# A change to a kernel

A Trainium2 kernel in Tile for eight cores. Each change is traced through the code before it is run; then its result is given, and at the end why.

## The inputs

From the reference program:

~~~python
kernel_name = 'mk_audio_tower_d1_tok_audfeat768_r4_43c7cb'
~~~

The reference program's inputs, by name, type and shape, before any split over the cores:

~~~text
x: bfloat16 [64, 256, 192]
L0_tok_gamma: bfloat16 [192]
L0_tok_beta: bfloat16 [192]
L0_tok_w: bfloat16 [192]
L0_tok_b: bfloat16 [1]
L0_attn_w_key: bfloat16 [512, 192]
L0_attn_w_value: bfloat16 [512, 192]
L0_attn_w_query: bfloat16 [512, 192]
L0_attn_w_gate: bfloat16 [8, 192]
L0_attn_w_out: bfloat16 [192, 512]
L0_ffn_gate_w: bfloat16 [192, 16]
L0_ffn_gate_b: bfloat16 [16]
L0_ffn_bias: bfloat16 [16]
L0_ffn_Wu: bfloat16 [16, 192, 128]
L0_ffn_bu: bfloat16 [16, 128]
L0_ffn_Wg: bfloat16 [16, 192, 128]
L0_ffn_bg: bfloat16 [16, 128]
L0_ffn_Wd: bfloat16 [16, 128, 192]
L0_ffn_bd: bfloat16 [16, 192]
L0_ffn_sWu: bfloat16 [192, 128]
L0_ffn_sbu: bfloat16 [128]
L0_ffn_sWg: bfloat16 [192, 128]
L0_ffn_sbg: bfloat16 [128]
L0_ffn_sWd: bfloat16 [128, 192]
L0_ffn_sbd: bfloat16 [192]
~~~

## The kernel

This version passes the check below.

~~~python
import contextlib
import ml_dtypes
import numpy as np
import concourse.bass as bass
import concourse.tile as tile
from concourse import mybir
F32 = mybir.dt.float32
I32 = mybir.dt.int32
BF = mybir.dt.bfloat16
ALU = mybir.AluOpType
ACTF = mybir.ActivationFunctionType
AX = mybir.AxisListType
PE = mybir.EngineType.PE
SP = mybir.EngineType.SP
DVE = mybir.EngineType.DVE
ACT = mybir.EngineType.Activation
POOL = mybir.EngineType.Pool
NB, D, S = 8, 192, 179
NH, E, HID = 8, 16, 128
DECAY = 0.95
EPS = 1e-5
TINY = -1e-30
NC_ = 6
QC = 4 * S
LAST = S - 160
TN = [128] * 5 + [4 * LAST]
NG = 6
HALF = 7
def input_shard_spec():
    return {}
def _consts():
    p = np.arange(128)
    s = p % 32
    t32 = np.tile(np.arange(32), 4)
    t19 = np.tile(np.arange(LAST), 4)
    hi = np.zeros((128, D))
    hi[np.arange(64), 128 + np.arange(64)] = 1
    hi[64 + np.arange(64), np.arange(64)] = 1
    mask = np.zeros((128, 204))
    mask[:, :128] = np.where(t32[None, :] > s[:, None], DECAY ** t32[None, :], 0.0)
    mask[:, 128:] = np.where(t19[None, :] > s[:, None], DECAY ** t19[None, :], 0.0)
    j = np.arange(256)
    thr = [np.where(j[None, :] < (128 * t + p)[:, None], TINY, 0.0) for t in range(2)]
    hb = [("eye", np.eye(128)), ("thr0", thr[0]), ("thr1", thr[1]),
          ("iota", np.broadcast_to(np.arange(D)[None, :], (128, D)))]
    h2 = [("ihi", hi), ("d32", np.broadcast_to(DECAY ** t32[None, :], (128, 128))),
          ("d19", np.broadcast_to(DECAY ** t19[None, :], (128, 4 * LAST)))]
    f = [("mask", mask), ("cg", np.stack([DECAY ** (-0.5 * (32.0 * c + s + 1.0)) for c in range(NC_)], 1))]
    out = []
    for group, dt in ((hb, ml_dtypes.bfloat16), (h2, ml_dtypes.bfloat16), (f, np.float32)):
        off, cols = {}, 0
        for name, a in group:
            off[name] = (cols, cols + a.shape[1])
            cols += a.shape[1]
        out.append((np.concatenate([a for _, a in group], 1).astype(dt), off))
    code = np.ascontiguousarray(np.broadcast_to((15 - np.arange(E, dtype=np.int32))[None, :], (128, E)))
    return out, code
def kernel(tc: tile.TileContext, ins: dict, outs: list) -> None:
    nc = tc.nc
    V = nc.vector
    A = nc.scalar
    G = nc.gpsimd
    T = nc.tensor
    out = outs[0][:, :, :]
    ins = {k: v[tuple(slice(None) for _ in v.shape)] for k, v in ins.items()}
    x = ins["x"]
    ((c1, o1), (c2, o2), (c3, o3)), code = _consts()
    c1_d = nc.inline_tensor(c1, name="c1_d")
    c2_d = nc.inline_tensor(c2, name="c2_d")
    c3_d = nc.inline_tensor(c3, name="c3_d")
    code_d = nc.inline_tensor(code, name="code_d")
    wt_d = nc.dram_tensor("wt_d", [NG, E, 256], BF)
    with contextlib.ExitStack() as es:
        P1 = es.enter_context(tc.sbuf_pool(name="p1", bufs=1))
        W2 = es.enter_context(tc.sbuf_pool(name="w2", bufs=2))
        W3 = es.enter_context(tc.sbuf_pool(name="w3", bufs=3))
        W6 = es.enter_context(tc.sbuf_pool(name="w6", bufs=12))
        W4 = es.enter_context(tc.sbuf_pool(name="w4", bufs=4))
        PS = es.enter_context(tc.psum_pool(name="ps", bufs=1))
        def ps(tag, bufs, shape=(128, 512), dt=F32):
            return PS.tile(list(shape), dt, tag=tag, bufs=bufs, name=tag)
        def misc(shape=(128, 512), dt=F32):
            return ps("misc", 2, shape, dt)
        def ubank(shape=(128, 512), dt=F32):
            return ps("u", 2, shape, dt)
        def gbank(shape=(128, 512), dt=F32):
            return ps("g", 2, shape, dt)
        def ybank(shape=(128, 2, D), dt=F32):
            return ps("y", 2, shape, dt)
        x0 = P1.tile([128, 1, 2, 2 * D], BF, name="x0")
        xs = P1.tile([128, NB, 2, 2 * D], BF, name="xs")
        k1 = P1.tile([128, c1.shape[1]], BF, name="k1")
        k2 = P1.tile([128, c2.shape[1]], BF, name="k2")
        k3 = P1.tile([128, c3.shape[1]], F32, name="k3")
        cod = P1.tile([128, E], I32, name="cod")
        C1 = lambda n: k1[:, o1[n][0]:o1[n][1]]
        C2 = lambda n: k2[:, o2[n][0]:o2[n][1]]
        C3 = lambda n: k3[:, o3[n][0]:o3[n][1]]
        eye = C1("eye")
        gb_ = P1.tile([128, 3, D], BF, name="gb_")
        tb = P1.tile([128, 1], BF, name="tb")
        wk = P1.tile([128, 4, 256], BF, name="wk")
        wv = P1.tile([128, 4, 256], BF, name="wv")
        wq = P1.tile([128, 4, D], BF, name="wq")
        wo = P1.tile([128, 2, 512], BF, name="wo")
        wgr = P1.tile([8, 256], BF, name="wgr")
        NE = E + 1
        wul = P1.tile([128, NE, HID], BF, name="wul")
        wgl = P1.tile([128, NE, HID], BF, name="wgl")
        whi = P1.tile([128, NE, HID], BF, name="whi")
        wd = P1.tile([128, NE, D], BF, name="wd")
        brow = P1.tile([64, HID], BF, name="brow")
        bdt = P1.tile([128, D], BF, name="bdt")
        gwl = P1.tile([128, 2, E], BF, name="gwl")
        gbb = P1.tile([128, 2, E], BF, name="gbb")
        gbr = P1.tile([1, E], BF, name="gbr")
        ones = P1.tile([1, 128], BF, name="ones")
        wz = P1.tile([128, 256], BF, name="wz")
        mhalf = P1.tile([128, 2], F32, name="mhalf")
        dmy = P1.tile([128, 1], F32, name="dmy")
        lnT0 = P1.tile([128, 2, D], BF, name="lnT0")
        KV = P1.tile([128, NC_, 2, 2, 256], BF, name="KV")
        order = es.enter_context(contextlib.ExitStack())
        order.enter_context(tc.manual_schedule(engines={PE, DVE, ACT, POOL, SP}))
        V.memset(dmy[:], 0.0)
        V.memset(wgr[:], 0.0)
        V.memset(bdt[:], 0.0)
        V.memset(gwl[:], 0.0)
        V.memset(brow[:], 0.0)
        V.memset(ones[:], 1.0)
        V.memset(lnT0[:, :, S:D], 0.0)
        G.memset(wz[:], 0.0)
        G.memset(mhalf[:], -0.5)
        G.memset(wk[:, :, D:256], 0.0)
        G.memset(wv[:, :, D:256], 0.0)
        G.memset(KV[:, :, :, 0, D:256], 0.0)
        def bcast(nm, n=D):
            return ins[nm].unsqueeze(0).to_broadcast([128, n])
        q = nc.sync
        a_ = nc.scalar
        a_.dma_start(out=x0[:, 0, :, D:2 * D], in_=x[0].rearrange("(t p) d -> p t d", t=2))
        a_.dma_start(out=gb_[:, 0], in_=bcast("L0_tok_gamma"))
        a_.dma_start(out=gb_[:, 1], in_=bcast("L0_tok_w"))
        a_.dma_start(out=gb_[:, 2], in_=bcast("L0_tok_beta"))
        a_.dma_start(out=tb[:], in_=bcast("L0_tok_b", 1))
        A.activation(out=dmy[:], in_=dmy[:], func=ACTF.Silu)
        q.dma_start(out=k1[:], in_=c1_d[:, :])
        pid = nc.sync.partition_id()
        def load_x(b):
            q.dma_start(out=xs[:, b:b + 2, :, D:2 * D].rearrange("p b t d -> p (b t) d"),
                        in_=x[bass.ds(pid * NB + b, 2)].rearrange("b (t p) d -> p (b t) d", t=2))
        q.dma_start(out=wgr[:, 0:D], in_=ins["L0_attn_w_gate"][:, :])
        load_x(0)
        q.dma_start(out=wk[:, :, 0:D], in_=ins["L0_attn_w_key"].rearrange("(a p) d -> p a d", p=128))
        q.dma_start(out=wv[:, :, 0:D], in_=ins["L0_attn_w_value"].rearrange("(a p) d -> p a d", p=128))
        load_x(2)
        q.dma_start(out=wq[:], in_=ins["L0_attn_w_query"].rearrange("(a p) d -> p a d", p=128))
        q.dma_start(out=wo[:, 0], in_=ins["L0_attn_w_out"][0:128])
        q.dma_start(out=wo[0:64, 1], in_=ins["L0_attn_w_out"][128:192])
        q.dma_start(out=k3[:], in_=c3_d[:, :])
        q.dma_start(out=k2[:], in_=c2_d[:, :])
        load_x(4)
        load_x(6)
        q.dma_start(out=gwl[:, 0], in_=ins["L0_ffn_gate_w"][0:128])
        q.dma_start(out=gwl[0:64, 1], in_=ins["L0_ffn_gate_w"][128:192])
        q.dma_start(out=gbr[:], in_=ins["L0_ffn_gate_b"].unsqueeze(0))
        q.dma_start(out=gbb[:, 1], in_=bcast("L0_ffn_bias", E))
        q.dma_start(out=cod[:], in_=code_d[:, :])
        q.dma_start(out=brow[0:16], in_=ins["L0_ffn_bu"][:, :])
        q.dma_start(out=brow[16:17], in_=ins["L0_ffn_sbu"].unsqueeze(0))
        q.dma_start(out=brow[32:48], in_=ins["L0_ffn_bg"][:, :])
        q.dma_start(out=brow[48:49], in_=ins["L0_ffn_sbg"].unsqueeze(0))
        q.dma_start(out=bdt[0:16], in_=ins["L0_ffn_bd"][:, :])
        q.dma_start(out=bdt[16:17], in_=ins["L0_ffn_sbd"].unsqueeze(0))
        q.dma_start(out=wul[:, E], in_=ins["L0_ffn_sWu"][0:128])
        q.dma_start(out=wgl[:, E], in_=ins["L0_ffn_sWg"][0:128])
        q.dma_start(out=whi[0:64, E], in_=ins["L0_ffn_sWu"][128:192])
        q.dma_start(out=whi[64:128, E], in_=ins["L0_ffn_sWg"][128:192])
        q.dma_start(out=wd[:, E], in_=ins["L0_ffn_sWd"][:, :])
        for e0, e1 in ((0, 3), (3, E)):
            q.dma_start(out=wul[:, e0:e1], in_=ins["L0_ffn_Wu"][e0:e1, 0:128].rearrange("e d h -> d e h"))
            q.dma_start(out=wgl[:, e0:e1], in_=ins["L0_ffn_Wg"][e0:e1, 0:128].rearrange("e d h -> d e h"))
            q.dma_start(out=whi[0:64, e0:e1], in_=ins["L0_ffn_Wu"][e0:e1, 128:192].rearrange("e d h -> d e h"))
            q.dma_start(out=whi[64:128, e0:e1], in_=ins["L0_ffn_Wg"][e0:e1, 128:192].rearrange("e d h -> d e h"))
            q.dma_start(out=wd[:, e0:e1], in_=ins["L0_ffn_Wd"][e0:e1].rearrange("e h d -> h e d"))
        gw = P1.tile([128, D], F32, name="gw")
        cst = P1.tile([128, 1], F32, name="cst")
        junk0 = P1.tile([128, D], F32, name="junk0")
        eyef = P1.tile([128, 128], F32, name="eyef")
        def lnpart(xt, b, t):
            return xt[:, b, t, 0:D]
        def xpart(xt, b, t):
            return xt[:, b, t, D:2 * D]
        def blk3(xt, b, t, k):
            return xt[:, b, t, 128 * k:128 * k + 128]
        class Stats:
            def __init__(self, xt, b0, nb, nm):
                n2 = nb * 2
                self.xt, self.b0, self.nm = xt, b0, nm
                self.st = P1.tile([128, n2, 6], F32, name=nm + "st")
                self.mv = P1.tile([128, n2, 2], F32, name=nm + "mv")
                self.dc = P1.tile([128, n2], F32, name=nm + "dc")
                self.rs = P1.tile([128, n2], F32, name=nm + "rs")
                self.nmr = P1.tile([128, n2], F32, name=nm + "nmr")
                self.s1 = P1.tile([128, n2], F32, name=nm + "s1")
                self.sc = P1.tile([128, n2], F32, name=nm + "sc")
                self.rk = P1.tile([128, n2], F32, name=nm + "rk")
                self.oh = P1.tile([128, nb, 2, D], BF, name=nm + "oh")
                self.sb = {}
            def bn(self, b):
                for t in range(2):
                    V.bn_stats(out=self.st[:, 2 * b + t], in_=xpart(self.xt, self.b0 + b, t))
            def ag(self, b):
                c2 = slice(2 * b, 2 * b + 2)
                for t in range(2):
                    V.bn_aggr(out=self.mv[:, 2 * b + t], in_=self.st[:, 2 * b + t])
                V.tensor_scalar(out=self.rs[:, c2], in0=self.mv[:, c2, 1], scalar1=EPS, scalar2=None, op0=ALU.add)
                G.tensor_tensor(out=self.rs[:, c2], in0=self.rs[:, c2], in1=mhalf[:], op=ALU.pow)
            def dots(self, b, eng):
                for t in range(2):
                    i = 2 * b + t
                    j = W2.tile([128, D], BF, name="junk")
                    eng.scalar_tensor_tensor(out=j[:], in0=xpart(self.xt, self.b0 + b, t), scalar=self.mv[:, i, 0:1],
                                             in1=gw[:], op0=ALU.subtract, op1=ALU.mult, accum_out=self.dc[:, i:i + 1])
            def score(self, b):
                c2 = slice(2 * b, 2 * b + 2)
                V.tensor_tensor(out=self.s1[:, c2], in0=self.dc[:, c2], in1=self.rs[:, c2], op=ALU.mult)
                V.scalar_tensor_tensor(out=self.nmr[:, c2], in0=self.mv[:, c2, 0], scalar=-1.0, in1=self.rs[:, c2],
                                       op0=ALU.mult, op1=ALU.mult)
                V.tensor_scalar(out=self.sc[:, c2], in0=self.s1[:, c2], scalar1=cst[:], scalar2=None, op0=ALU.add)
            def pe(self, b):
                sb = self.sb[b] = misc((128, 256))
                for t in range(2):
                    i = b * 2 + t
                    T.matmul(sb[:, t * 128:(t + 1) * 128], lhsT=self.sc[:, i:i + 1].to_broadcast([128, 128]),
                             rhs=eyef[:], start=(t == 0), stop=True, skip_group_check=True)
            def ln(self, b, eng=None):
                for t in range(2):
                    i = b * 2 + t
                    o_, i_ = lnpart(self.xt, self.b0 + b, t), xpart(self.xt, self.b0 + b, t)
                    if eng is None:
                        A.activation(out=o_, in_=i_, func=ACTF.Identity, scale=self.rs[:, i:i + 1],
                                     bias=self.nmr[:, i:i + 1])
                    else:
                        eng.tensor_scalar(out=o_, in0=i_, scalar1=self.rs[:, i:i + 1], scalar2=self.nmr[:, i:i + 1],
                                          op0=ALU.mult, op1=ALU.add)
            def rank(self, b):
                for t in range(2):
                    i = b * 2 + t
                    j = W2.tile([128, 256], BF, name="junk2")
                    V.scalar_tensor_tensor(out=j[:], in0=self.sb[b][:], scalar=self.sc[:, i:i + 1], in1=C1("thr%d" % t),
                                           op0=ALU.subtract, op1=ALU.is_gt, accum_out=self.rk[:, i:i + 1])
            def hot(self, b, eng):
                for t in range(2):
                    i = b * 2 + t
                    eng.tensor_scalar(out=self.oh[:, b, t], in0=C1("iota"), scalar1=self.rk[:, i:i + 1], scalar2=None,
                                      op0=ALU.is_equal)
        mps = ybank()
        pa2 = ybank((128, 512))
        def warm(n):
            for _ in range(n):
                T.matmul(pa2[:, 0:256], lhsT=wz[:, 0:128], rhs=wz[:], start=True, stop=True)
        warm(27)
        z = Stats(x0, 0, 1, "z")
        o = Stats(xs, 0, 4, "o")
        w_ = Stats(xs, 4, 4, "w")
        z.bn(0)
        z.ag(0)
        V.tensor_copy(eyef[:], eye)
        wgT = misc((128, 16), BF)
        wgs = P1.tile([128, 16], BF, name="wgs")
        T.transpose(wgT[:, 0:8], wgr[:, 0:128], eye[0:8, 0:8])
        T.transpose(wgT[:, 8:16], wgr[:, 128:256], eye[0:8, 0:8])
        A.copy(wgs[:], wgT[:])
        wge = P1.tile([128, 16, 64], BF, name="wge")
        G.tensor_copy(wge[:], wgs[:].unsqueeze(2).to_broadcast([128, 16, 64]))
        V.tensor_tensor(out=gw[:], in0=gb_[:, 0], in1=gb_[:, 1], op=ALU.mult)
        z.dots(0, V)
        V.scalar_tensor_tensor(out=junk0[:], in0=gb_[:, 2], scalar=1.0, in1=gb_[:, 1], op0=ALU.mult, op1=ALU.mult,
                               accum_out=cst[:])
        V.tensor_tensor(out=cst[:], in0=cst[:], in1=tb[:], op=ALU.add)
        z.score(0)
        z.pe(0)
        z.ln(0, G)
        o.bn(0)
        z.rank(0)
        z.hot(0, V)
        o.ag(0)
        wT = {}
        def turn(nm, w):
            t_ = ubank((128, 2, 512), BF)
            for a in range(4):
                T.transpose(t_[:, 0, a * 128:(a + 1) * 128], w[:, a, 0:128], eye)
                T.transpose(t_[:, 1, a * 128:(a + 1) * 128], w[:, a, 128:256], eye)
            wT[nm] = P1.tile([128, 2, 512], BF, name="wT" + nm)
            A.copy(wT[nm][:], t_[:])
        turn("k", wk)
        turn("v", wv)
        warm(3)
        tp = misc((128, 2, D))
        for blk in range(2):
            for t in range(2):
                T.matmul(tp[:, blk], lhsT=blk3(x0, 0, t, blk), rhs=z.oh[:, 0, t], start=(blk == 0 and t == 0),
                         stop=(t == 1), skip_group_check=True)
        V.tensor_copy(lnT0[:, :, 0:S], tp[:, :, 0:S])
        woT = P1.tile([128, 4, D], BF, name="woT")
        def turn_out(a2):
            t_ = misc((128, 2, 256), BF)
            for a in range(2):
                aa = a2 * 2 + a
                T.transpose(t_[:, a, 0:128], wo[:, 0, aa * 128:(aa + 1) * 128], eye)
                T.transpose(t_[:, a, 128:192], wo[0:64, 1, aa * 128:(aa + 1) * 128], eye[0:64, 0:64])
            A.activation(out=woT[:, 2 * a2:2 * a2 + 2], in_=t_[:, :, 0:D], func=ACTF.Copy, scale=0.05)
        kT0 = P1.tile([128, 4, D], BF, name="kT0")
        vT0 = P1.tile([128, 4, D], BF, name="vT0")
        def kv0(a):
            kv = ubank((128, 2, D))
            zz = gbank((128, D))
            for blk in range(2):
                T.matmul(zz[:], lhsT=wge[:, 8 * blk + 2 * a:8 * blk + 2 * a + 2].rearrange("p a c -> p (a c)"),
                         rhs=lnT0[:, blk], start=(blk == 0), stop=(blk == 1))
            for i, nm in enumerate("kv"):
                for blk in range(2):
                    T.matmul(kv[:, i], lhsT=wT[nm][:, blk, a * 128:(a + 1) * 128], rhs=lnT0[:, blk],
                             start=(i == 0 and blk == 0), stop=(blk == 1), skip_group_check=True)
            th = W2.tile([128, D], F32, name="th0")
            A.activation(out=th[:], in_=zz[:], func=ACTF.Tanh, scale=0.5)
            A.copy(kT0[:, a], kv[:, 0])
            return lambda: V.scalar_tensor_tensor(out=vT0[:, a], in0=th[:], scalar=1.0, in1=kv[:, 1], op0=ALU.add,
                                                  op1=ALU.mult)
        o.dots(0, V)
        warm(6)
        v0 = kv0(0)
        v1 = kv0(1)
        warm(4)
        o.bn(1)
        o.score(0)
        o.pe(0)
        o.ln(0)
        o.ag(1)
        v0()
        v2 = kv0(2)
        o.dots(1, V)
        o.rank(0)
        o.hot(0, G)
        v1()
        warm(6)
        v3 = kv0(3)
        o.score(1)
        o.pe(1)
        turn_out(0)
        warm(4)
        turn_out(1)
        warm(5)
        o.ln(1)
        o.bn(2)
        o.ag(2)
        v2()
        o.dots(2, V)
        v3()
        o.rank(1)
        o.hot(1, G)
        o.score(2)
        o.pe(2)
        o.bn(3)
        o.ag(3)
        o.ln(2, G)
        o.dots(3, V)
        bias = P1.tile([128, 64], F32, name="bias")
        bmin = P1.tile([128, 1], F32, name="bmin")
        bpos = P1.tile([128, E], F32, name="bpos")
        KT = P1.tile([128, NC_, 2, 2, 128], BF, name="KT")
        Mb = P1.tile([128, NC_, 2, D], BF, name="Mb")
        def chunk(c):
            kvs = []
            for hb in range(2):
                kv = (ubank if hb else gbank)((128, 2 * D))
                kvs.append(kv)
                for h4 in range(4):
                    h = hb * 4 + h4
                    r0 = 64 * (h % 2)
                    for i, (l, r) in enumerate([(kT0, wq), (vT0, woT)]):
                        T.matmul(kv[32 * h4:32 * h4 + 32, i * D:(i + 1) * D],
                                 lhsT=l[r0:r0 + 64, h // 2, 32 * c:32 * c + 32], rhs=r[r0:r0 + 64, h // 2],
                                 start=(i == 0), stop=(i == 1), tile_position=(r0, 32 * h4), skip_group_check=True)
            yield
            for hb in range(2):
                A.activation(out=KV[:, c, hb, :, 0:D], in_=kvs[hb][:].rearrange("p (i d) -> p i d", i=2),
                             func=ACTF.Copy, scale=C3("cg")[:, c:c + 1])
            yield
            kt = misc((128, 2, 2, 128), BF)
            for hb in range(2):
                for blk in range(2):
                    T.transpose(kt[:, hb, blk], KV[:, c, hb, 0, 128 * blk:128 * blk + 128], eye)
            if c < NC_ - 1:
                for blk in range(2):
                    for hb in range(2):
                        T.matmul(mps[:, blk], lhsT=KV[:, c, hb, 0, 128 * blk:128 * blk + 128], rhs=KV[:, c, hb, 1, 0:D],
                                 start=(c == 0 and hb == 0 and blk == 0), stop=(hb == 1), skip_group_check=True)
            yield
            A.activation(out=KT[:, c], in_=kt[:], func=ACTF.Copy, scale=float(DECAY ** (32 * c)))
            if c < NC_ - 1:
                A.activation(out=Mb[:, c + 1], in_=mps[:], func=ACTF.Copy, scale=float(DECAY ** (32 * (c + 1))))
            yield
        xTs, xDs = {}, {}
        for g_ in range(NG):
            xTs[g_] = P1.tile([128, 3, 256 if g_ % 3 < 2 else QC - 512], BF, name="xT%d" % g_)
            xDs[g_] = P1.tile([128, 2, 256 if g_ % 3 < 2 else QC - 512], BF, name="xD%d" % g_)
        def gather_mm(qd, pa, k, b4):
            oh = (o, w_)[qd].oh
            for t in range(2):
                T.matmul(pa[:].rearrange("p (c b s) -> p c b s", c=4, b=4)[:, :, b4],
                         lhsT=blk3(xs, qd * 4 + b4, t, k), rhs=oh[:, b4, t, 0:128].rearrange("p (c s) -> p c s", c=4),
                         start=(b4 == 0 and t == 0), stop=(t == 1), skip_group_check=True)
        def decayed(g_, lo):
            n = 256 - lo
            G.tensor_tensor(out=xDs[g_][:, :, lo:256].rearrange("p k (c s) -> p k c s", s=128),
                            in0=xTs[g_][:, 0:2, lo:256].rearrange("p k (c s) -> p k c s", s=128),
                            in1=C2("d32").unsqueeze(1).unsqueeze(1).to_broadcast([128, 2, n // 128, 128]), op=ALU.mult)
        def gather_last(qd, k):
            pb = misc((128, QC - 512))
            oh = (o, w_)[qd].oh
            for b4 in range(4):
                for (a0, n0, n1) in ((b4 * 32, 128, 160), (128 + b4 * LAST, 160, S)):
                    for t in range(2):
                        T.matmul(pb[:, a0:a0 + n1 - n0], lhsT=blk3(xs, qd * 4 + b4, t, k), rhs=oh[:, b4, t, n0:n1],
                                 start=(b4 == 0 and t == 0 and n0 == 128), stop=(t == 1), skip_group_check=True)
            yield
            A.copy(xTs[3 * qd + 2][:, k], pb[:])
            if k < 2:
                G.tensor_tensor(out=xDs[3 * qd + 2][:, k, 0:128], in0=xTs[3 * qd + 2][:, k, 0:128], in1=C2("d32"),
                                op=ALU.mult)
                G.tensor_tensor(out=xDs[3 * qd + 2][:, k, 128:], in0=xTs[3 * qd + 2][:, k, 128:], in1=C2("d19"),
                                op=ALU.mult)
            yield
        def gather1():
            for k in range(3):
                pa = misc()
                for b4 in range(4):
                    gather_mm(1, pa, k, b4)
                yield
                for h in range(2):
                    A.copy(xTs[3 + h][:, k], pa[:, 256 * h:256 * h + 256])
                if k == 2:
                    decayed(3, 128)
                yield
            yield
            decayed(4, 0)
            yield
        grp = {}
        wbfs = [P1.tile([128, 2, 128], BF, name="wbf%d" % i) for i in range(3)]
        for t_ in wbfs:
            G.memset(t_[:], 0.0)
            G.memset(t_[:, :, 16:17], 1.0)
        def front(gi):
            qd, g3 = divmod(gi, 3)
            xT, xD = xTs[gi], xDs[gi]
            ns = [TN[2 * g3], TN[2 * g3 + 1]]
            last = ns[1] != 128
            h1 = W4.tile([128, 2, D], F32, name="h1")
            xtT = W4.tile([128, 2, 256], BF, name="xtT")
            wbf = wbfs[gi % 3]
            mv2 = W2.tile([128, 2, 2], F32, name="mv2")
            st2 = W2.tile([128, 2, 6], F32, name="st2")
            rst = W2.tile([128, 2], F32, name="rst")
            xt = W2.tile([128, 2, 256], BF, name="xt")
            sp = misc((128, 2, 2, 128))
            for j in range(2):
                c = 2 * g3 + j
                for hb in range(2):
                    for blk in range(2):
                        T.matmul(sp[:, j, hb, 0:ns[j]], lhsT=KT[:, c, hb, blk], rhs=xT[:, blk, j * 128:j * 128 + ns[j]],
                                 start=(j == 0 and hb == 0 and blk == 0), stop=(blk == 1), skip_group_check=True)
            yield
            sT = W2.tile([128, 2, 2, 128], BF, name="sT")
            mk = C3("mask")
            if not last:
                V.tensor_tensor(out=sT[:].rearrange("p j h n -> p (j h) n"), in0=sp[:].rearrange("p j h n -> p (j h) n"),
                                in1=mk[:, 0:128].unsqueeze(1).to_broadcast([128, 4, 128]), op=ALU.mult)
            else:
                V.tensor_tensor(out=sT[:, 0], in0=sp[:, 0], in1=mk[:, 0:128].unsqueeze(1).to_broadcast([128, 2, 128]),
                                op=ALU.mult)
                V.tensor_tensor(out=sT[:, 1, :, 0:ns[1]], in0=sp[:, 1, :, 0:ns[1]],
                                in1=mk[:, 128:128 + ns[1]].unsqueeze(1).to_broadcast([128, 2, ns[1]]), op=ALU.mult)
            yield
            hp = misc((128, 2, D))
            for j in range(2):
                c, n = 2 * g3 + j, ns[j]
                cs = slice(j * 128, j * 128 + n)
                o_ = hp[0:n, j]
                mm = [(o_, xT[:, 1, cs], C2("ihi")), (hp[0:n, j, 0:128], xT[:, 0, cs], eye),
                      (hp[0:n, j, 64:192], xT[:, 2, cs], eye)]
                if c > 0:
                    mm += [(o_, xD[:, blk, cs], Mb[:, c, blk]) for blk in range(2)]
                mm += [(o_, sT[:, j, hb, 0:n], KV[:, c, hb, 1, 0:D]) for hb in range(2)]
                for i, (ot, l, r) in enumerate(mm):
                    T.matmul(ot, lhsT=l, rhs=r, start=(i == 0 and j == 0), stop=(i == len(mm) - 1), skip_group_check=True)
            yield
            if last:
                V.memset(mv2[:], 1.0)
                V.memset(h1[:, 1], 0.0)
            for j in range(2):
                V.bn_stats(out=st2[0:ns[j], j], in_=hp[0:ns[j], j])
            for j in range(2):
                V.bn_aggr(out=mv2[0:ns[j], j], in_=st2[0:ns[j], j])
            if last:
                A.copy(h1[:, 0], hp[:, 0])
                A.copy(h1[0:ns[1], 1], hp[0:ns[1], 1])
            else:
                A.copy(h1[:], hp[:])
            V.tensor_scalar(out=rst[:], in0=mv2[:, :, 1], scalar1=EPS, scalar2=None, op0=ALU.add)
            G.tensor_tensor(out=rst[:], in0=rst[:], in1=mhalf[:], op=ALU.pow)
            yield
            yield
            nm2 = W2.tile([128, 2], F32, name="nm2")
            V.scalar_tensor_tensor(out=nm2[:], in0=mv2[:, :, 0], scalar=-1.0, in1=rst[:], op0=ALU.mult, op1=ALU.mult)
            yield
            yield
            for j in range(2):
                A.activation(out=xt[:, j, 0:D], in_=h1[:, j], func=ACTF.Identity, scale=rst[:, j:j + 1],
                             bias=nm2[:, j:j + 1])
            A.copy(xt[:, :, D:256], xt[:, :, 128:D])
            yield
            tp2 = misc((128, 2, 256), BF)
            for j in range(2):
                for blk in range(2):
                    T.transpose(tp2[:, blk, j * 128:(j + 1) * 128], xt[:, j, 128 * blk:128 * blk + 128], eye)
            yield
            A.copy(xtT[:], tp2[:])
            grp[gi] = dict(h1=h1, xtT=xtT, ns=ns, last=last)
            yield
            lgp = misc((128, 2, E))
            for j in range(2):
                for blk in range(2):
                    T.matmul(lgp[:, j], lhsT=xtT[:, blk, j * 128:(j + 1) * 128], rhs=gwl[:, blk],
                             start=(j == 0 and blk == 0), stop=False, skip_group_check=True)
                T.matmul(lgp[:, j], lhsT=ones[:], rhs=gbr[:], start=False, stop=True, skip_group_check=True)
            yield
            r3 = W2.tile([128, 2], F32, name="r3")
            V.tensor_reduce(out=r3[:], in_=lgp[:], axis=AX.X, op=ALU.max, negate=True)
            yield
            yield
            th = W2.tile([128, 2, E], F32, name="th")
            for j in range(2):
                A.activation(out=th[:, j], in_=lgp[:, j], func=ACTF.Tanh, bias=r3[:, j:j + 1])
            yield
            yield
            lg = W2.tile([128, 2, E], F32, name="lg")
            V.tensor_scalar(out=lg[:], in0=th[:], scalar1=-1.0, scalar2=1.0, op0=ALU.mult, op1=ALU.add)
            V.reciprocal(lg[:], lg[:])
            ex = W2.tile([128, 2, E], F32, name="ex")
            sm = W2.tile([128, 2], F32, name="sm")
            V.scalar_tensor_tensor(out=ex[:], in0=th[:], scalar=1.0, in1=lg[:], op0=ALU.add, op1=ALU.mult)
            V.tensor_reduce(out=sm[:], in_=ex[:], axis=AX.X, op=ALU.add)
            V.reciprocal(sm[:], sm[:])
            yield
            yield
            pr = W2.tile([128, 2, E], F32, name="pr")
            V.scalar_tensor_tensor(out=pr[:], in0=ex[:], scalar=2.5, in1=sm[:].unsqueeze(2).to_broadcast([128, 2, E]),
                                   op0=ALU.mult, op1=ALU.mult)
            s_ = W2.tile([128, 2, E], F32, name="s_")
            V.tensor_tensor(out=s_[:], in0=pr[:], in1=bpos[:].unsqueeze(1).to_broadcast([128, 2, E]), op=ALU.add)
            gs = W2.tile([128, 2, 8], F32, name="gs")
            s2 = s_[:].rearrange("p t (g k) -> p t g k", k=2)
            V.tensor_tensor(out=gs[:], in0=s2[:, :, :, 0], in1=s2[:, :, :, 1], op=ALU.add)
            crow = lambda n: cod[:, 16 - n:16].unsqueeze(1).to_broadcast([128, 2, n])
            V.scalar_tensor_tensor(out=s_[:].bitcast(I32), in0=s_[:].bitcast(I32), scalar=-16, in1=crow(16),
                                   op0=ALU.bitwise_and, op1=ALU.bitwise_or)
            V.scalar_tensor_tensor(out=gs[:].bitcast(I32), in0=gs[:].bitcast(I32), scalar=-16, in1=crow(8),
                                   op0=ALU.bitwise_and, op1=ALU.bitwise_or)
            yield
            yield
            m8 = W2.tile([128, 2, 8], F32, name="m8")
            n8 = W2.tile([128, 2, 8], F32, name="n8")
            for j in range(2):
                V.max(out=m8[:, j], in_=gs[:, j])
            V.tensor_tensor(out=gs[:], in0=gs[:], in1=m8[:, :, 3:4].to_broadcast([128, 2, 8]), op=ALU.is_ge)
            V.tensor_tensor(out=s2, in0=s2, in1=gs[:].unsqueeze(3).to_broadcast([128, 2, 8, 2]), op=ALU.mult)
            yield
            yield
            for j in range(2):
                V.max(out=n8[:, j], in_=s_[:, j])
            V.tensor_tensor(out=s_[:], in0=s_[:], in1=n8[:, :, 3:4].to_broadcast([128, 2, E]), op=ALU.is_ge)
            V.tensor_tensor(out=wbf[:, :, 0:E], in0=s_[:], in1=pr[:], op=ALU.mult)
            yield
            wTt = W3.tile([128, 256], BF, name="wTt")
            wtp = misc((128, 2, 128), BF)
            for j in range(2):
                T.transpose(wtp[:, j], wbf[:, j], eye)
            yield
            A.copy(wTt[:], wtp[:].rearrange("p a b -> p (a b)"))
            wba = W2.tile([128, HALF, 256], BF, name="wba")
            wbb = W2.tile([128, E - HALF, 256], BF, name="wbb")
            nc.sync.dma_start(out=wt_d[gi], in_=wTt[0:E, :])
            grp[gi].update(wT=wTt, wb=lambda e, k: wba[:, e:e + k] if e < HALF else wbb[:, e - HALF:e - HALF + k])
            nc.sync.dma_start(out=wba[:], in_=wt_d[gi, 0:HALF].unsqueeze(0).to_broadcast([128, HALF, 256]))
            nc.sync.dma_start(out=wbb[:], in_=wt_d[gi, HALF:E].unsqueeze(0).to_broadcast([128, E - HALF, 256]))
            yield
        evs = [P1.tile([128, 8, 2 * D], BF, name="ev%d" % i) for i in range(NG - 1)]
        evl = [P1.tile([128, 8, D], BF, name="evl%d" % i) for i in range(2)]
        cc = es.enter_context(tc.collective(replica_groups=[list(range(8))],
                                            shared_outs=[e_[:] for e_ in evs + evl], sems=NG + 1))
        PAIRS = [(E, 0)] + [(e, e + 1) for e in range(1, 15, 2)] + [(15,)]
        def up(gi, pair):
            d = grp[gi]
            xtT = d["xtT"]
            gn = sum(d["ns"])
            U = ubank((128, 2, 256))
            Gt = gbank((128, 2, 256))
            for i, e in enumerate(pair):
                T.matmul(U[:, i, 0:gn], lhsT=wul[:, e], rhs=xtT[:, 0, 0:gn], start=(i == 0), stop=False,
                         skip_group_check=True)
                T.matmul(Gt[:, i, 0:gn], lhsT=wgl[:, e], rhs=xtT[:, 0, 0:gn], start=(i == 0), stop=False,
                         skip_group_check=True)
            for i, e in enumerate(pair):
                T.matmul(U[:, i, 0:gn], lhsT=whi[0:64, e], rhs=xtT[0:64, 1, 0:gn], start=False, stop=True,
                         skip_group_check=True)
                T.matmul(Gt[:, i, 0:gn], lhsT=whi[64:128, e], rhs=xtT[64:128, 1, 0:gn], start=False, stop=True,
                         skip_group_check=True)
            yield
            su = W3.tile([128, 2, 256], BF, name="su")
            act = W6.tile([128, 2, 256], BF, name="act")
            for i, e in enumerate(pair):
                A.activation(out=su[:, i, 0:gn], in_=U[:, i, 0:gn], func=ACTF.Silu, bias=bias[:, e:e + 1])
            for i, e in enumerate(pair):
                V.scalar_tensor_tensor(out=act[:, i, 0:gn], in0=Gt[:, i, 0:gn], scalar=bias[:, 32 + e:33 + e],
                                       in1=su[:, i, 0:gn], op0=ALU.add, op1=ALU.mult)
            yield act
        def weigh(gi, pair, act):
            d = grp[gi]
            gn = sum(d["ns"])
            aw = W3.tile([128, 2, 256], BF, name="aw")
            i0 = 1 if pair[0] == E else 0
            e, k = pair[i0], len(pair) - i0
            wb = d["wb"](e, k)
            eng = V if gi == NG - 1 and pair[0] > 12 and pair[0] != E else G
            eng.tensor_tensor(out=aw[:, i0:i0 + k, 0:gn], in0=act[:, i0:i0 + k, 0:gn], in1=wb[:, :, 0:gn], op=ALU.mult)
            return [(e_, act[:, 0] if e_ == E else aw[:, i]) for i, e_ in enumerate(pair)]
        def down(gi, first, res, final):
            d = grp[gi]
            ns = d["ns"]
            if first:
                d["y"] = ybank()
                for j in range(2):
                    T.matmul(d["y"][0:ns[j], j], lhsT=d["wT"][:, j * 128:j * 128 + ns[j]], rhs=bdt[:], start=(j == 0),
                             stop=False, skip_group_check=True)
            y = d["y"]
            for e, a in res:
                for j in range(2):
                    T.matmul(y[0:ns[j], j], lhsT=a[:, j * 128:j * 128 + ns[j]], rhs=wd[:, e], start=False,
                             stop=final, skip_group_check=True)
        def finish(gi):
            d = grp[gi]
            y, ns = d["y"], d["ns"]
            d["yo"] = yo = [W2.tile([128, D], BF, name="yo%d" % j) for j in range(2)] if gi == NG - 1 else \
                W2.tile([128, 2, D], BF, name="yo")
            if d["last"]:
                V.memset(yo[1][:] if gi == NG - 1 else yo[:, 1], 0.0)
                for j in range(2):
                    V.tensor_tensor(out=yo[j][0:ns[j]] if gi == NG - 1 else yo[0:ns[j], j], in0=y[0:ns[j], j],
                                    in1=d["h1"][0:ns[j], j], op=ALU.add)
            else:
                V.tensor_tensor(out=yo[:], in0=y[:], in1=d["h1"][:], op=ALU.add)
        def send(gi):
            yo = grp[gi]["yo"]
            parts = [(evs[gi][:], yo[:].rearrange("p a d -> p (a d)"), gi)] if gi < NG - 1 else \
                [(evl[j][:], yo[j][:], gi + j) for j in range(2)]
            for ev, src, sm in parts:
                inc = cc.remote_dma_broadcast_einops(ev, src, remote_sem=cc.sems[sm], repeat="R p f -> S p R f")
                cc.wait_inc(cc.sems[sm], inc or 16, acquire=[ev])
        def store(gi):
            if gi < NG - 1:
                for _ in range(4):
                    yield
            ns = grp[gi]["ns"]
            qd, g3 = divmod(gi, 3)
            for j in range(2):
                c = 2 * g3 + j
                n4 = ns[j] // 4
                for b4 in range(4):
                    q_ = nc.scalar if gi == NG - 1 and b4 % 2 else nc.sync
                    ev = evs[gi][b4 * n4:(b4 + 1) * n4, :, j * D:(j + 1) * D] if gi < NG - 1 else \
                        evl[j][b4 * n4:(b4 + 1) * n4]
                    q_.dma_start(out=out.rearrange("(r w) s d -> s w r d", r=8)[32 * c:32 * c + n4, qd * 4 + b4], in_=ev)
                    if b4 % 2 == 1:
                        yield
        def step(*gens):
            for g_ in gens:
                next(g_, None)
        ck = [chunk(c) for c in range(NC_)]
        F = [front(i) for i in range(NG)]
        warm(4)
        step(ck[0], ck[1], ck[0], ck[1])
        warm(6)
        o.score(3)
        o.rank(2)
        o.pe(3)
        o.ln(3, G)
        step(ck[0], ck[0])
        o.hot(2, V)
        o.rank(3)
        o.hot(3, V)
        pas = [ubank(), gbank(), pa2]
        def gathers(*bs):
            for b4 in bs:
                for k in range(3):
                    gather_mm(0, pas[k], k, b4)
        gathers(0, 1, 2)
        step(ck[1], ck[1])
        w_.bn(0)
        gathers(3)
        V.tensor_copy(xTs[0][:, 0], pas[0][:, 0:256])
        A.copy(xTs[0][:, 1], pas[1][:, 0:256])
        V.tensor_copy(xTs[0][:, 2], pas[2][:, 0:256])
        decayed(0, 128)
        step(F[0])
        warm(7)
        w_.ag(0)
        w_.bn(1)
        A.copy(xTs[1][:, 1], pas[1][:, 256:512])
        step(F[0])
        step(F[0])
        V.tensor_copy(xTs[1][:, 0], pas[0][:, 256:512])
        V.tensor_copy(xTs[1][:, 2], pas[2][:, 256:512])
        step(F[0])
        decayed(1, 0)
        w_.ag(1)
        step(ck[2])
        bT = misc((128, 64), BF)
        T.transpose(bT[:], brow[:], eye[0:64, 0:64])
        warm(14)
        step(F[0], F[0], F[0], F[0])
        w_.dots(0, V)
        V.tensor_copy(bias[:], bT[:])
        V.tensor_scalar(out=gwl[:], in0=gwl[:], scalar1=0.5, scalar2=None, op0=ALU.mult)
        V.tensor_scalar(out=gbr[:], in0=gbr[:], scalar1=0.5, scalar2=None, op0=ALU.mult)
        step(F[0], F[0])
        step(ck[2])
        V.tensor_reduce(out=bmin[:], in_=gbb[:, 1], axis=AX.X, op=ALU.min)
        V.tensor_scalar(out=bpos[:], in0=gbb[:, 1], scalar1=bmin[:], scalar2=2.5, op0=ALU.subtract, op1=ALU.mult)
        w_.bn(2)
        w_.ag(2)
        w_.dots(1, V)
        w_.bn(3)
        w_.ag(3)
        warm(6)
        step(F[0], F[0], F[0], F[0])
        at = {}
        def plan(slot, gen, bank=True):
            at.setdefault(slot, []).append((gen, bank))
        def fn(a=None, b=None):
            if a:
                a()
            yield
            if b:
                b()
            yield
        def plan_front(i, slots):
            for sl, bank in zip(slots, (1, 1, 0, 0, 1, 1, 0, 0, 0, 0, 0, 1)):
                if sl is not None:
                    plan(sl, F[i], bank)
        plan_front(0, (None,) * 7 + (0, 0, 1, 1, 2))
        for b in range(4):
            if b > 1:
                plan(b, fn(b=lambda b=b: w_.dots(b, V)), False)
            plan(2 + b, fn(b=lambda b=b: w_.score(b)), False)
            plan(3 + b, fn(a=lambda b=b: w_.pe(b), b=lambda b=b: (w_.rank(b), w_.hot(b, V if b == 3 else G), w_.ln(b, G))))
        plan(0, ck[2])
        plan(1, ck[3], False)
        plan(2, ck[3])
        plan(3, ck[4], False)
        plan(4, ck[4])
        plan(4, ck[5], False)
        plan(5, ck[5])
        for k in range(3):
            plan((1, 2, 5)[k], gather_last(0, k))
        plan_front(1, (2, 4, 5, 6, 7, 8, 9, 10, 11, 12, 12, 13))
        plan_front(2, (7, 9, 11, 12, 14, 15, 16, 17, 18, 19, 19, 20))
        g1 = gather1()
        for sl, bank in zip((8, 9, 10, 11), (1, 1, 1, 0)):
            plan(sl, g1, bank)
        for k in range(3):
            plan(13 + k, gather_last(1, k))
        for i, s0 in ((3, 12), (4, 19), (5, 27)):
            plan_front(i, [s0 + k for k in (0, 2, 4, 5, 7, 8, 9, 10, 11, 12, 13, 14)])
        lag = (4, 7, 5, 2, 0, 0)
        pend_w, pend_d, stores, ends = [], [], [], []
        for sl in range(9 * NG + 6):
            gi, p = divmod(sl, 9)
            todo = at.get(sl, [])
            n, first = 0, []
            while todo and (n + todo[0][1] <= 2):
                n += todo[0][1]
                first.append(todo.pop(0)[0])
            step(*first)
            if gi < NG:
                u_ = up(gi, PAIRS[p])
                next(u_)
            step(*first)
            if gi < NG:
                pend_w.append((sl, gi, p, next(u_)))
            for g_ in ends:
                finish(g_)
                send(g_)
                stores.append(store(g_))
            ends = []
            for k in range(2):
                if pend_w and sl - pend_w[0][0] >= lag[pend_w[0][1]]:
                    _, g_, p_, a = pend_w.pop(0)
                    pend_d.append((sl, g_, p_, weigh(g_, PAIRS[p_], a)))
            for g_, _ in todo:
                step(g_)
                step(g_)
            while pend_d and sl - pend_d[0][0] >= (2 if gi < NG else 0):
                _, g_, p_, res = pend_d.pop(0)
                down(g_, p_ == 0, res, p_ == 8)
                if p_ == 8:
                    ends.append(g_)
            step(*stores)
        for g_ in ends:
            finish(g_)
            send(g_)
            stores.append(store(g_))
        for f in stores:
            for _ in f:
                pass
~~~

## The check

Each version is built for the chip and then run in the instruction-level simulator with its race detector on. The run must end, and the outputs must be finite and agree with the reference within bounds. A version can fail by a data race, a semaphore race, a deadlock, NaN or inf, wrong values, a read of memory that it has not written, or a refusal by the build. The simulator fills memory that was never written with NaN and refuses most reads of bytes that still belong to an earlier tile. Tile gives a tile its slot at its first write; tiles of one tag take their slots in the order in which the code first writes them, while other ready work may be reordered; a deadlock over slots is found when the kernel is built.

## Change 1, to the kernel above

~~~diff
--- before.py
+++ after.py
@@ -74,7 +74,7 @@
         P1 = es.enter_context(tc.sbuf_pool(name="p1", bufs=1))
         W2 = es.enter_context(tc.sbuf_pool(name="w2", bufs=2))
         W3 = es.enter_context(tc.sbuf_pool(name="w3", bufs=3))
-        W6 = es.enter_context(tc.sbuf_pool(name="w6", bufs=12))
+        W6 = es.enter_context(tc.sbuf_pool(name="w6", bufs=14))
         W4 = es.enter_context(tc.sbuf_pool(name="w4", bufs=4))
         PS = es.enter_context(tc.psum_pool(name="ps", bufs=1))
         def ps(tag, bufs, shape=(128, 512), dt=F32):
@@ -774,16 +774,16 @@
         plan(5, ck[5])
         for k in range(3):
             plan((1, 2, 5)[k], gather_last(0, k))
-        plan_front(1, (2, 4, 5, 6, 7, 8, 9, 10, 11, 12, 12, 13))
-        plan_front(2, (7, 9, 11, 12, 14, 15, 16, 17, 18, 19, 19, 20))
+        plan_front(1, (2, 4, 5, 6, 7, 8, 9, 9, 10, 11, 12, 14))
+        plan_front(2, (7, 9, 11, 12, 14, 16, 17, 18, 19, 20, 21, 23))
         g1 = gather1()
         for sl, bank in zip((8, 9, 10, 11), (1, 1, 1, 0)):
             plan(sl, g1, bank)
         for k in range(3):
             plan(13 + k, gather_last(1, k))
-        for i, s0 in ((3, 12), (4, 19), (5, 27)):
-            plan_front(i, [s0 + k for k in (0, 2, 4, 5, 7, 8, 9, 10, 11, 12, 13, 14)])
-        lag = (4, 7, 5, 2, 0, 0)
+        for i, s0 in ((3, 11), (4, 17), (5, 25)):
+            plan_front(i, [s0 + k for k in (0, 2, 4, 5, 7, 9, 10, 11, 12, 13, 14, 16)])
+        lag = (4, 8, 8, 3, 0, 0)
         pend_w, pend_d, stores, ends = [], [], [], []
         for sl in range(9 * NG + 6):
             gi, p = divmod(sl, 9)
~~~

### Trace

1. Hunk by hunk.
   - `W6` bufs 12 → 14: tag `act`, [128, 2, 256] BF, 1024 B per partition each.
   - `plan_front(1, ...)` and `plan_front(2, ...)`: new slots for F[1] and F[2], touching misc banks and the W2, W3 and W4 tags.
   - `s0` for fronts 3, 4, 5 becomes 11, 17, 25 (was 12, 19, 27), with offsets (0,2,4,5,7,9,10,11,12,13,14,16).
   - `lag` becomes (4, 8, 8, 3, 0, 0): later `weigh`, `down` and `finish`.

2. Space. Two more `act` tiles add 2048 B. Summed over the pools, P1 is about 145.8 KB (36,864 B of it `evs` and `evl`), W2 29.0 KB, W3 7.7 KB, W4 10.2 KB and W6 14.3 KB. That is roughly 207,000 B, against the about 208 KiB that the Trainium skill's SBUF page leaves usable. It fits by nearly 6 KB.

3. Does `front` still finish in its slots? It has 24 yields. Each planned slot steps it twice, and each of fronts 1 to 5 has 12 slots.
   - k=0: `sp`, `sT`. k=1: `hp`, then statistics and `h1`. k=4: `tp2`, then `xtT` and `grp`. k=5/6: `lgp`, `th`. k=11: `wtp`, then the `wb` loads.
   - F[1] has slot 9 twice, so both passes step it twice; its order holds.

4. Is `grp[gi]` set before `up(gi)` at slot 9·gi? k=4 falls at slots 7, 14, 18, 24, 32 for fronts 1 to 5; needed at 9, 18, 27, 36, 45. It holds.

5. When does `weigh` run? `pend_w` is a FIFO, popped when `sl - pend_w[0][0] >= lag[...]`, at most two per slot.
   - gi=0: slots 4..12.
   - gi=1: ups at 9..17, lag 8, so 17..25, one per slot.
   - gi=2: ups at 18..26, so 26..34.
   - gi=3: from 34 in pairs, to 38. gi=4: from 39.
   - `wb` is emitted at 14, 23, 27, 33, 41 for gi=1 to 5, before the first weigh at 17, 26, 34, 39, 45.

6. Does `act` run out? Act n finds a free slot if act n-14 and all before it are finished. With lag 8, the weigh of act n-14 is at n-6, and the p=0 act, read directly by `down`, is finished at n-4. Fourteen suffice.

7. `wba`/`wbb` (two bufs): F[4] writes at slot 33, and gi=2's last weigh, which reads `wbb`, is at slot 34. SP therefore waits for a later Pool instruction. That weigh needs gi=2's own `wb`, `act` and an `aw` tile freed by earlier downs, none of which is behind that SP load. This is a stall, not a cycle.

8. `h1` in `W4` (four bufs) is held until `finish(gi)`, which reads `d["h1"]`. When are the slots freed?
   - gi=0: p8 is weighed at 12 and goes down at 14 (`>= 2`), with finish in slot 15. F[4] first writes `h1` at k=1, slot 19, and takes that slot.
   - gi=1: p8 has its up at 17, weigh at 25 and down at the end of slot 27. `ends` is then [1], so `finish(1)` is issued in slot 28.
   - gi=2: p8 is weighed at 34, so its finish is later still. Fronts 3 and 4 finish later again.

9. When does F[5] first write `h1`? s0=25, so k=1 is slot 27, and the second pass of that slot runs the statistics part. At slot 27 the bank entries are F[3] k=11 and F[5] k=1, total 2, so F[5] is in `first`. Even as a leftover it would run before that slot's `down`. For gi=5, `ns` is [128, 76], so `last` is true and the first write is `V.memset(h1[:, 1], 0.0)`, on VectorE.

10. Is any `h1` slot free then? F[1] to F[4] hold all four: `h1` was written at slots 4, 9, 13 and 19, and none of the four has finished. The first release is by `V.tensor_tensor(out=yo[:], in0=y[:], in1=d["h1"][:], op=ALU.add)` in slot 28, also on VectorE.

11. Could VectorE take the finish first? `order.enter_context(tc.manual_schedule(engines={PE, DVE, ACT, POOL, SP}))` names DVE, so the written order holds there. The memset waits for the add, and the add stands behind the memset in the same engine's order. This is a cycle. With the earlier numbers, gi=1 finished in slot 27 and F[5] wrote `h1` at slot 29, which kept four tiles enough.

12. Remaining: F[5]'s `xtT` at slot 32 reuses F[1]'s, last read at slot 17; `wTt` for F[4] reuses F[1]'s, read at slot 19. Both close.

13. Weighing: no new operand, dtype or unwritten read appears. The `h1` cycle does not depend on timing, and it stops slot allocation at build time, before any run. The forecast is a deadlock over the `h1` slots.

Verdict before the run: it deadlocks (chance of passing: 4 in 100).

### Result

The version deadlocked.

~~~text
concourse.bass_interp.DeadlockException: Deadlock detected!
Tile h1_1979 (needed by I-2087, InstMemset from kernel.py::501) is waiting for a slot of tag 'h1' (without tag= or offset=, a tile's tag is its name) of pool 'w4' (bufs=4); all of that tag's slots are held by h1_1230, h1_1418, h1_1677, h1_972.
Tile u_2143 (needed by I-2145, InstMatmult from kernel.py::611) is waiting for a slot of tag 'u' (without tag= or offset=, a tile's tag is its name) of pool 'ps' (bufs=2); all of that tag's slots are held by u_2067, u_2106.
If the tiles on a line above must be live at the same time, raise bufs= for their tag or give some of them another tag.
Core 0, ins I-2088, InstBNStats from kernel.py::503 deadlocked waiting for instruction I-2087, InstMemset from kernel.py::501 to start in instruction I-2088
Core 0, ins I-2089, InstBNStats from kernel.py::503 deadlocked waiting for instruction I-2088, InstBNStats from kernel.py::503 to start in instruction I-2089
Core 0, ins I-2090, InstBNStatsAggregate from kernel.py::505 deadlocked waiting for instruction I-2088, InstBNStats from kernel.py::503 to complete in instruction I-2090
Core 0, ins I-2090, InstBNStatsAggregate from kernel.py::505 deadlocked waiting for instruction I-2089, InstBNStats from kernel.py::503 to start in instruction I-2090
Core 0, ins I-2091, InstBNStatsAggregate from kernel.py::505 deadlocked waiting for instruction I-2090, InstBNStatsAggregate from kernel.py::505 to start in instruction I-2091
Core 0, ins I-2092, InstTensorCopy from kernel.py::507 deadlocked waiting for instruction I-2088, InstBNStats from kernel.py::503 to complete in instruction I-2092
Core 0, ins I-2092, InstTensorCopy from kernel.py::507 deadlocked waiting for instruction I-2089, InstBNStats from kernel.py::503 to complete in instruction I-2092
Core 0, ins I-2093, InstTensorCopy from kernel.py::508 deadlocked waiting for instruction I-2087, InstMemset from kernel.py::501 to complete in instruction I-2093
[cut]
~~~

## Trying a fix

Steps 9 to 11 found it: h1_1979 is F[5]'s tile, I-2087 its `V.memset(h1[:, 1], 0.0)`, and h1_972, h1_1230, h1_1418 and h1_1677 belong to F[1] to F[4]. A fifth `h1` buffer keeps the new slots and lags.

~~~diff
--- before.py
+++ after.py
@@ -458,5 +458,5 @@
             ns = [TN[2 * g3], TN[2 * g3 + 1]]
             last = ns[1] != 128
-            h1 = W4.tile([128, 2, D], F32, name="h1")
+            h1 = W4.tile([128, 2, D], F32, tag="h1", bufs=5, name="h1")
             xtT = W4.tile([128, 2, 256], BF, name="xtT")
             wbf = wbfs[gi % 3]
~~~

Six groups need six `h1` tiles; F[0]'s slot and the fifth serve F[4] and F[5], so the memset no longer waits for `finish(1)`. The extra 1,536 B brings about 207,060 B to 208,600 B, under about 212,800 B. A hidden fault could lie in slot 27, where F[5]'s `hp` is the third misc tile, but F[3]'s `A.copy` of `wtp` comes early enough in ScalarE's order. The weighing pairs from slot 34 are the remaining risk. Chance of passing: 88 in 100.

The patched version passed the check.

The run confirms that a fifth `h1` buffer cures the cycle and that the pools fit; the patched version was not run on a chip. It adds no order and keeps the new plans, lags and fourteen `act` buffers, giving up only 1,536 B per partition. The forecast's slot 27 and the weighing pairs from slot 34 stopped nothing in this run. Which free slot each of F[4] and F[5] takes is not shown. It does not matter, since F[0]'s is free again and F[5] finds at most four tiles live.

## Why change 1 failed

The deciding rule is the stated one: Tile gives a tile its slot at its first write, here the memset. `manual_schedule` names DVE, so the releasing add cannot move ahead of that memset on VectorE. In the original kernel `finish(1)` came in slot 27 and front 5's first write in slot 29, and that order protected four slots.

On a chip. The build stops while the instructions are being ordered, so no program exists and nothing reaches a chip.

The trace in hindsight. The decision lies in steps 8 to 11, which hold. Recounted, the weigh slots 17..25 and 26..34, the `wb` slots 14, 23, 27, 33 and 41, and the pool total near 207,000 B hold as well.

The patched version keeps the new `lag`, plans and fourteen `act` tiles and passes, so the conclusions of steps 5, 6, 7 and 12 stopped nothing. It also fits with one more `h1` tile, which supports step 2. The trace named no second fault, and the run showed none. The trace did not mention the waiting `u` tile. That wait is likely downstream: an `h1` copy in ScalarE's order waits for the memset, and later `Silu` reads of `U` stand behind it.

To carry over. When a change delays the last reader of a rotating tile or brings forward a later group's first write, count the live tiles of that tag at that write. If both are on one engine kept in written order, check that the releasing read is written before the write that needs the slot. If they are on different engines, follow the queues and waits from the releasing read back, and check that none of them leads to that write.
